# A change to a kernel

A Trainium2 kernel in raw Bass. Each change is traced through the code before it is run; then its result is given, and at the end why.

## The inputs

The reference program's inputs, by name, type and shape:

~~~text
L0_attn_x: float32 [4, 1024, 128]
L0_attn_qkv_w: float32 [384, 128]
L0_attn_temperature: float32 [16, 1, 1]
L0_attn_proj_w: float32 [128, 128]
L0_attn_proj_b: float32 [128]
L0_ffn_weight_q: int8 [128, 128]
L0_ffn_weight_scale: float32 [128]
L0_ffn_bias: float32 [128]
L1_attn_Wq: float32 [128, 128]
L1_attn_Wk: float32 [128, 128]
L1_attn_Wv: float32 [128, 128]
L1_attn_q_gamma: float32 [8]
L1_attn_q_beta: float32 [8]
L1_attn_k_gamma: float32 [8]
L1_attn_k_beta: float32 [8]
L1_attn_Wo: float32 [128, 128]
L1_attn_bo: float32 [128]
L1_ffn_w_gate: int32 [384, 128]
L1_ffn_w_up: int32 [384, 128]
L1_ffn_w_down: int32 [128, 384]
~~~

## The kernel

This version passes the check below. Parts that the changes do not touch are left out, as marked.

~~~python
from contextlib import ExitStack
import numpy as np
import concourse.bass as bass
from concourse import mybir
ALU = mybir.AluOpType
ACT = mybir.ActivationFunctionType
AX = mybir.AxisListType
F32 = mybir.dt.float32
F32R = mybir.dt.float32r
BF16 = mybir.dt.bfloat16
I32 = mybir.dt.int32
I8 = mybir.dt.int8
P = 128
B, S, C = 4, 1024, 128
H, D = 16, 8
GH = 4
GB = H // GH
HR = P // GH
SR = HR // 2
HALF = 512
NH2 = S // HALF
KT = S // P
TC = HALF // P
NCH = B * S // HALF
HID = 384
NJ = HID // P
PARTS = 2
PRODUCTS = PARTS * PARTS
SLOTS = 3
PS = 8
KB = 4
VB = 4
BK = HALF // 32
ACC, SIDE = 6, 7
LN_EPS = 1e-5
MAGIC = float(3 << 22)
RSQRT_SEED = 0x5F1FFFF9
RSQRT_STEP = 0.703952253
BOUND = 60.0
MARGIN = 1.01
NR = GH * TC
CHUNKS = [(0, 0), (0, 1), (0, 2), (0, 3), (1, 0), (0, 4), (1, 1), (0, 5),
          (1, 2), (0, 6), (1, 3), (0, 7), (1, 4), (1, 5), (1, 6), (1, 7)]
PASSES = [(layer, c // NH2, c % NH2, g) for layer, c in CHUNKS for g in range(GB)]
NP = len(PASSES)
def keys_of(layer, qh):
    return HALF * (qh + 1) if layer else S
# ... lines 48 to 69 left out
STEPS = []
# ... lines 71 to 73 left out
NS = len(STEPS)
HOLDS = [[s for s in range(NS) if p_ in [x[0] for x in STEPS[s][1]]] for p_ in range(NP)]
FIRST, LAST_STEP = [x[0] for x in HOLDS], [x[-1] for x in HOLDS]
STEPS = [(*x, FIRST[x[0]] == s, LAST_STEP[x[0]] == s) for s, x in enumerate(STEPS)]
MASKED = [2 * sum(x[3] for x in STEPS[:s + 1]) for s in range(NS)]
def passes_of(layer, c):
    return [p for p, (l, b, qh, g) in enumerate(PASSES) if (l, b * NH2 + qh) == (layer, c)]
def first_slot(p):
    return (2 * FIRST[p] - 3) // 2 if p else 0
LN_UNITS = [("dve", n, 0) for n in ("ln_stats", "ln_aggr", "ln_rs1", "ln_rs2", "ln_out")]
QKT = [("pe", "qkT", 1), ("pe", "qkT", 0)]
PREP = [("pe", "qkv", t) for t in range(TC)] + \
       [("dve", n, 0) for n in ("square", "norms", "rs1", "rs2", "scale")] + QKT
MID = LN_UNITS + \
# ... lines 88 to 92 left out
LAST = LN_UNITS + [("pe", "normT", 0)] + \
# ... lines 94 to 96 left out
CONSTS = [("dve", "weights", 0), ("dve", "centre", 0), ("dve", "rot", 0), ("dve", "rot", 1)]
UNITS = {"prep": PREP, "mid": MID, "last": LAST, "consts": CONSTS}
def lane(name, c):
    return "mid" if (name, c) == ("last", NCH - 2) else name
def norm_number(name, c):
    return c + 1 if name == "mid" or c < NCH - 2 else NCH + 1 if c == NCH - 2 else NCH - 1
TANH_AT = 2
FIRST_KEYS = [("prep", 1, "pe", "firstT", 1), ("prep", 1, "dve", "scale_k", 0), ("prep", 1, "pe", "qkT", 1), ("prep", 1, "dve", "scale_q", 0), ("prep", 1, "pe", "qkT", 0)]
def lanes():
    unit = lambda name, c: [(name, c, *u) for u in UNITS[name]]
    turns = []
    for p in range(1, NP, 2):
        turns.append((None, p, "dve", "turn", p))
        if PASSES[p][3] == GB - 1 and p < NP - 1:
            turns += [(None, p, "dve", "yT", p), (None, p, "pe", "proj", p)]
    return {"p": FIRST_KEYS + [u for c in range(2, NCH) for u in unit("prep", c)],
            "m": [u for c in range(NCH) for u in unit("mid", c)] + unit("last", NCH - 2),
            "l": [u for c in range(NCH - 2) for u in unit("last", c)],
            "c": unit("consts", 0), "t": turns}
ORDER = """
# ... lines 117 to 138 left out
def side_order():
    left = {k: iter(x) for k, x in lanes().items()}
    slots = ORDER.split()
    assert len(slots) == NS + 1
    order = [[next(left[k]) for k in x if k in left] for x in slots]
    assert all(next(x, None) is None for x in left.values())
    return order, {s for s, x in enumerate(slots) if "<" in x}, {s for s, x in enumerate(slots) if "|" in x}
SIDE_ORDER, FRONT, BETWEEN = side_order()
def number_fills():
    out, n = {}, 0
    for name, c, e, what, k in [x for items in SIDE_ORDER for x in items]:
        if e == "pe":
            out[name, c, what, k] = n
            n += 1
    return out
FILL = number_fills()
def slot_of(name, c, what, k):
    for s, items in enumerate(SIDE_ORDER):
        for x in items:
            if (x[0], x[1], x[3], x[4]) == (name, c, what, k):
                return s
    assert (name, c) in (("prep", 0), ("prep", 1), ("last", NCH - 1)), (name, c, what, k)
    return -1 if name == "prep" else NS + 1
def check_order():
    for p, (layer, b, qh, g) in enumerate(PASSES):
        job = ("prep", "mid")[layer]
        if p >= GB:
            for c in range(b * NH2, b * NH2 + (NH2 if layer == 0 else qh + 1)):
                assert slot_of(job, c, "qkT", 0) < first_slot(p) - 1, (p, c)
        for c in range((b + 2) * NH2, min((b + 3) * NH2, NCH)):
            assert slot_of(job, c, "qkv", TC - 1) > LAST_STEP[p - VB] + 4 if p >= VB else True, (p, c)
    outs = [slot_of("last", c, "ln_out_y", 1) for c in range(NCH)]
    assert outs == sorted(outs), outs
check_order()
class Chain:
    def __init__(self, eng, sem):
        self.eng, self.sem, self.n = eng, sem, 0
    def step(self, ins):
        self.n += 1
        ins.then_inc(self.sem, 1)
        return self.n
    def need(self):
        self.eng.wait_ge(self.sem, self.n)
    def link(self, ins):
        self.step(ins)
        self.need()
def bc(ap, shape):
    return ap.to_broadcast(shape)
def rsqrt_first(v, ch, y, x, t):
    ch.link(v.tensor_scalar(y.bitcast(I32), x.bitcast(I32), -0.5, float(RSQRT_SEED), ALU.mult, ALU.add))
    ch.link(v.scalar_tensor_tensor(out=t, in0=y, scalar=-RSQRT_STEP, in1=y, op0=ALU.mult, op1=ALU.mult))
    ch.link(v.tensor_tensor(t, t, x, ALU.mult))
    ch.link(v.scalar_tensor_tensor(out=y, in0=t, scalar=RSQRT_STEP * 2.38924456, in1=y, op0=ALU.add, op1=ALU.mult))
def rsqrt_second(v, ch, y, x, t):
    root = 0.375 ** 0.5
    ch.link(v.scalar_tensor_tensor(out=t, in0=y, scalar=root, in1=y, op0=ALU.mult, op1=ALU.mult))
    ch.link(v.tensor_tensor(t, t, x, ALU.mult))
    ch.link(v.scalar_tensor_tensor(out=t, in0=t, scalar=-1.25 / root, in1=t, op0=ALU.add, op1=ALU.mult))
    ch.link(v.scalar_tensor_tensor(out=y, in0=t, scalar=1.875, in1=y, op0=ALU.add, op1=ALU.mult))
def program(nc, a, ctx):
    sb = lambda n, s, d: ctx.enter_context(nc.sbuf_tensor(n, s, d))
    sem = lambda n: ctx.enter_context(nc.semaphore(n))
    parts_dram = nc.dram_tensor("parts_scratch", (2, 2, B, GB * P, S), F32, kind="Internal").ap()
    shift_dram = nc.dram_tensor("shift_scratch", (GH * PARTS, HALF), F32, kind="Internal").ap()
# ... lines 203 to 222 left out
    k_st = sb("k_st", [P, KB, S], F32R)
# ... lines 224 to 239 left out
    warm = sb("warm", [P, HALF], BF16)
    job = {}
    for name in ("prep", "mid"):
        job[name] = {
            "qkv": sb(f"{name}_qkv", [P, TC, 3 * C], F32),
            "qk": sb(f"{name}_qk", [P, TC, 2 * C], F32), "st": sb(f"{name}_st", [P, 3, TC * 32], F32),
            "part": sb(f"{name}_part", [P, 2, PARTS, HALF], F32R),
        }
# ... lines 248 to 269 left out
    gate_sb = sb("gate_sb", [P, 2, HALF], F32)
    ps = ctx.enter_context(nc.psum_tensor("ps", [P, 8, HALF], F32))
    acc, side = ps[:, ACC, :], ps[:, SIDE, :]
    FIRST_BANK, V_BANK = (5, 4), 5
    side_b = side.bitcast(BF16)[:, 0:HALF]
    def slot(k):
        q = k % SLOTS
        return ps[:, 2 * q:2 * q + 2, :]
    w_in, small_in, late_in = sem("w_in"), sem("small_in"), sem("late_in")
    x_first_in, x_rest_in = sem("x_first_in"), sem("x_rest_in")
    pool_consts, flags_made, late_consts = sem("pool_consts"), sem("flags_made"), sem("late_consts")
    rows_in = [sem(f"rows_in{n}") for n in range(KB)]
    second_rows_in = sem("second_rows_in")
    v_in, more_v_in = sem("v_in"), sem("more_v_in")
    scores_ready = sem("scores_ready")
    probs_ready = sem("probs_ready")
    masked = sem("masked")
    sums_ready = sem("sums_ready")
    sums_turned = sem("sums_turned")
    side_filled, side_read = sem("side_filled"), sem("side_read")
    x_in = [sem(f"x_in{n}") for n in range(2)]
    warm_ready, head_qkv, norms_ready = sem("warm_ready"), sem("head_qkv"), sem("norms_ready")
    tcol_made, first_scaled, first_turned = sem("tcol_made"), sem("first_scaled"), sem("first_turned")
    first_signed, first_made, head_high = sem("first_signed"), sem("first_made"), sem("head_high")
# ... lines 294 to 298 left out
    qkv_copied = sem("qkv_copied")
    v_stored = named("v_stored")
    qk_ready = named("qk_ready")
    parts_ready = sem("parts_ready")
    parts_out = {n: [sem(f"{n}_{x}_out") for x in ("q", "k")] for n in job}
    second_k_out = sem("second_k_out")
    own = {n: sem(f"{n}_own") for n in ("prep", "mid", "last", "turn")}
    xq_ready = sem("xq_ready")
    bias_added = sem("bias_added")
    attn_ready, norm_ready = sem("attn_ready"), {n: sem(f"{n}_norm") for n in tok}
    tanh_ready, out_ready, y_out = sem("tanh_ready"), sem("out_ready"), sem("y_out")
    row_scores, row_read, shift_made = sem("row_scores"), sem("row_read"), sem("shift_made")
    shiftT_ps, shift_copied, shift_own = sem("shiftT_ps"), sem("shift_copied"), sem("shift_own")
    shift_out, shift_in = sem("shift_out"), sem("shift_in")
    POOL_CONSTS = 11
    HEAD_SQUARES = 2
    WARM = 8
    NLATE = 9
    layer_job = ("prep", "mid")
    buffers = lambda name, c: job["mid" if (name, c) == ("prep", 1) else name]
    PAIR = 2 * P
    pair = lambda h: slice(h * PAIR, (h + 1) * PAIR)
    tiles = lambda h: slice(2 * h, 2 * h + 2)
    TURN_BANK, DOWN_BANK = (4, 5), (ACC, SIDE, 0, 1)
    HOLD = (5, 18, 2, 2, 6)
    th_of = lambda j: th[:, 0, :] if j == 0 else th_end[j - 1]
    tiles_of = lambda c: slice((c % NH2) * TC, (c % NH2 + 1) * TC)
    def chunks_needed(layer, b, qh):
        return b * NH2 + (NH2 if layer == 0 else qh + 1)
    def first_rows(eng, p, u, dst, y):
        part = job["prep"]["part"][p * HR:(p + 1) * HR, u, y % PARTS if u else y // PARTS, :]
        eng.dma_start(dst[y:P:PRODUCTS, p, 0:HALF].bitcast(F32), part.bitcast(F32)).then_inc(rows_in[p], 16)
    def parts_sent(eng, name, u, n):
        pools = (name, u) == ("prep", 1) and n > 1
        eng.wait_ge(parts_out[name][u], 16 * PARTS * (n - pools))
        if pools:
            eng.wait_ge(second_k_out, 16 * PARTS)
    def wait_copied(eng, name, c):
        if (name, c) in (("prep", 0), ("prep", 1)):
            eng.wait_ge(qkv_copied, c + 1)
        else:
            eng.wait_ge(side_read, FILL[name, c, "qkv", TC - 1] + 1)
    def send_parts(eng, name, c, u):
        if (name, c) == ("prep", 0):
            eng.wait_ge(parts_ready, 2 - u)
        else:
            eng.wait_ge(side_read, FILL[name, c, "qkT", u] + 1)
        view = parts_dram[layer_job.index(name), u, c // NH2].rearrange("(r y) s -> r y s", y=PRODUCTS)
        for p in range(PARTS):
            y = slice(p, PRODUCTS, PARTS) if u else slice(p * PARTS, (p + 1) * PARTS)
            eng.dma_start(view[:, y, (c % NH2) * HALF:(c % NH2 + 1) * HALF],
                         bc(buffers(name, c)["part"][:, u, p, :].bitcast(F32).unsqueeze(1), [P, PARTS, HALF])
                         ).then_inc(second_k_out if (name, c, u) == ("prep", 1, 1) else parts_out[name][u], 16)
    block = ctx.enter_context(nc.Block())
    @block.sync
    def _(sp):
        def load_x(c):
            if c >= 2:
                wait_copied(sp, "prep", c - 2)
            sp.dma_start(xT[:, c % 2, :], a["xT"][:, c * HALF:(c + 1) * HALF]).then_inc(x_in[c % 2], 16)
        def rows(p, u, dst, cols, done):
            layer, b, qh, g = PASSES[p]
            sp.dma_start(dst.bitcast(F32), parts_dram[layer, u, b, g * P:(g + 1) * P, cols]).then_inc(done, 16)
        def load_rows(p):
            layer, b, qh, g = PASSES[p]
            for u in range(2):
                parts_sent(sp, layer_job[layer], u, chunks_needed(layer, b, qh))
            if p >= KB:
                sp.wait_ge(scores_ready, 2 * (LAST_STEP[p - KB] + 1))
            keys = keys_of(layer, qh)
            rows(p, 1, k_st[:, p % KB, 0:keys], slice(0, keys), rows_in[p % KB])
            rows(p, 0, q_st[:, p % KB, :], slice(qh * HALF, (qh + 1) * HALF), rows_in[p % KB])
        def store_parts(name, c, u):
            send_parts(sp, name, c, u)
        def store_out(c):
            if c == NCH - 1:
                for h in range(2):
                    sp.wait_ge(*((out_act, 1) if h else (out_ready, c + 1)))
                    sp.dma_start(a["out"][c * HALF + h * PAIR:c * HALF + (h + 1) * PAIR, :].rearrange("(t p) c -> p t c", p=P),
                                 yo[:, tiles(h), :]).then_inc(y_out, 16)
                return
            sp.wait_ge(out_ready, c + 1)
            sp.dma_start(a["out"][c * HALF:(c + 1) * HALF, :].rearrange("(t p) c -> p t c", p=P), yo[:]).then_inc(y_out, 16)
# ... lines 382 to 384 left out
        for dst, src in ((w_qkv[1], a["w1_qkv"]),
                         (w_out[:, 0, :], a["w0_proj"]), (w_out[:, 1, :], a["w1_out"]),
                         (w_ffn8[:], a["w0_ffn"]), (w_hid_i[:, 0, :], a["w_gate"]),
                         (w_hid_i[:, 1, :], a["w_up"]),
                         (w_hid_i[:, 2, :].rearrange("p (j c) -> p j c", j=NJ),
                          a["w_down"].rearrange("(j p) c -> p j c", p=P)),
                         (vecs[:].rearrange("p n c -> p (n c)"), a["vecs"].partition_broadcast(P)),
                         (rope[:].rearrange("p t a d -> p t (a d)"), a["rope"].rearrange("(t p) a -> p t a", p=P))):
            sp.dma_start(dst, src).then_inc(late_in, 16)
        load_x(2)
        for u, dst in ((1, k_st), (0, q_st)):
            for low in range(PARTS):
                sp.wait_ge(*((parts_ready, 2 - u) if low else (head_high, 2 - u)))
                for y in range(PRODUCTS):
                    if (y % PARTS if u else y // PARTS) == low:
                        first_rows(sp, 1, u, dst, y)
        sp.wait_ge(flags_made, 1)
        far_scores = sp.value_load(far_any[0:1, 0:1], min_val=0, max_val=1)
        sp.wait_ge(side_read, FILL["prep", 1, "qkT", 1] + 1)
        for y in range(PRODUCTS):
            sp.dma_start(k_st[y:P:PRODUCTS, 1, HALF:S].bitcast(F32),
                         job["mid"]["part"][HR:2 * HR, 1, y % PARTS, :].bitcast(F32)).then_inc(second_rows_in, 16)
        store_parts("prep", 0, 1)
        store_parts("prep", 0, 0)
        store_parts("prep", 1, 0)
        def shift_rows(p):
            sp.wait_ge(shift_copied, p + 1)
            sp.dma_start(shift_dram.rearrange("r (t q) -> (r t) q", q=P), shiftT[:]).then_inc(shift_out, 16)
            sp.wait_ge(shift_out, p * 16 + 16)
            for h in range(GH):
                sp.dma_start(shift_st[h * HR:h * HR + PARTS, p % 2, :].bitcast(F32),
                             shift_dram[h * PARTS:(h + 1) * PARTS, :]).then_inc(shift_in, 16)
        todo = [(first_slot(p), 0, "shifts", p, None) for p in range(NP)]
        for p in range(2, NP):
# ... lines 419 to 431 left out
        def steps(shifted):
            for _, _, what, n, u in todo:
# ... lines 434 to 438 left out
                elif what == "x_all":
                    sp.dma_start(x_all[:, n, :, :], a["x"][n * HALF:(n + 1) * HALF, :]
                                 .rearrange("(t p) c -> p t c", p=P)).then_inc(x_rest_in if n else x_first_in, 16)
                elif what == "x":
                    load_x(n)
# ... lines 444 to 456 left out
    def _(pool):
        g_ = nc.gpsimd
        g_.memset(ident[:], 0.0).then_inc(pool_consts, 1)
        pool.wait_ge(pool_consts, 1)
        g_.affine_select(out=ident[:], in_=ident[:], compare_op=ALU.not_equal, fill=1.0, base=0,
                         pattern=[[-1, P]], channel_multiplier=1).then_inc(pool_consts, 1)
        g_.memset(v_st[:, 0], 0.0).then_inc(pool_consts, 1)
        pool.wait_ge(pool_consts, 3)
        g_.memset(v_st[:, 0, :, :, D:D + 1], 1.0).then_inc(pool_consts, 1)
        def store_v(name, c):
            wait_copied(pool, name, c)
            g_.tensor_copy(v_all[:, layer_job.index(name), c // NH2 % 2, tiles_of(c), :],
                           buffers(name, c)["qkv"][:, :, 2 * C:3 * C]).then_inc(v_stored[name], 1)
        def copy_v(p, t):
            layer, b, qh, g = PASSES[p]
            return g_.tensor_copy(v_st[:, p % VB, t, :, p % 2 * SR:p % 2 * SR + D], v_all[:, layer, b % 2, t, g * GH * D:(g + 1) * GH * D]
                                  .rearrange("p t (h d) -> p t h d", d=D))
        def load_v(p):
            layer, b, qh, g = PASSES[p]
            if p >= VB:
                pool.wait_ge(sums_ready, LAST_STEP[p - VB] + 1)
            pool.wait_ge(v_stored[layer_job[layer]], chunks_needed(layer, b, qh))
            copy_v(p, slice(0, keys_of(layer, qh) // P)).then_inc(v_in, 1)
        def add_bias(p):
            layer, b, qh, g = PASSES[p]
            c = b * NH2 + qh
            if p == GB - 1:
                pool.wait_ge(late_in, 16 * NLATE)
                pool.wait_ge(x_first_in, 16)
            elif p == 2 * GB - 1:
                pool.wait_ge(x_rest_in, 16 * (NCH - 1))
            if layer:
                pool.wait_ge(side_filled, FILL["mid", c, "normT", 0] + 1)
            g_.tensor_tensor(x_all[:, c, :, :], x_all[:, c, :, :], bc(vecs[:, 3 * layer, :].unsqueeze(1), [P, TC, C]),
                             ALU.add).then_inc(bias_added, 1)
        def mask(s):
            for pr in range(2):
                k = 2 * s + pr
                pool.wait_ge(probs_ready, k + 1)
                for x, kt, lo, at, n in STEPS[s][1]:
                    block_ = probs[:, k % PS, :, at:at + P]
                    op = g_.affine_select(out=block_, in_=block_, compare_op=ALU.is_ge, fill=0.0, base=0,
                                          pattern=[[0, 2], [1, P]], channel_multiplier=-1)
                op.then_inc(masked, 1)
        pool.wait_ge(qkv_copied, 1)
        pool.sem_inc(v_stored["prep"], 1)
        pool.wait_ge(pool_consts, 4)
        copy_v(0, slice(0, TC)).then_inc(v_in, 1)
        store_v("prep", 1)
        pool.wait_ge(v_stored["prep"], 2)
        copy_v(0, slice(TC, KT)).then_inc(more_v_in, 1)
        g_.memset(v_st[:, 1:VB], 0.0).then_inc(pool_consts, 1)
        g_.memset(future[:], 0.0).then_inc(pool_consts, 1)
        pool.wait_ge(pool_consts, 6)
        g_.memset(v_st[:, 1:VB:2, :, :, SR + D:SR + D + 1], 1.0).then_inc(pool_consts, 1)
        g_.memset(v_st[:, 2, :, :, D:D + 1], 1.0).then_inc(pool_consts, 1)
        g_.affine_select(out=future[:], in_=future[:], compare_op=ALU.is_ge, fill=-1e38, base=0,
                         pattern=[[-1, P]], channel_multiplier=1).then_inc(pool_consts, 1)
        g_.tensor_copy(ident_b[:], ident[:]).then_inc(pool_consts, 1)
        pool.wait_ge(pool_consts, 10)
        g_.memset(shift_parts[:].bitcast(F32), 0.0).then_inc(pool_consts, 1)
        g_.memset(ones_st[:].bitcast(F32), 1.0).then_inc(pool_consts, 1)
        todo = [(slot_of("prep", 1, "qkT", 1) + 1, 0, "send", 1)] + [(s + 1, 0, "mask", s) for s in range(NS) if STEPS[s][3]]
        for p in range(1, NP):
            layer, b, qh, g = PASSES[p]
            got = [slot_of(layer_job[layer], c, "qkv", TC - 1) for c in range(chunks_needed(layer, b, qh))]
            todo.append((max([LAST_STEP[p - VB] + 3 if p >= VB else 0] + [s + 1 for s in got]), 2, "load", p))
        for name in job:
            for c in range(2 if name == "prep" else 0, NCH):
                todo.append((slot_of(name, c, "qkv", TC - 1) + 1, 1, name, c))
        todo += [(FIRST[p - 1], 3, "bias", p) for p in range(GB - 1, NP, GB)]
        todo.sort(key=lambda x: x[:2])
# ... lines 529 to 540 left out
    def _(act):
        def tanh(c, j):
            act.wait_ge(side_read, FILL["last", c, "gate", j] + 1)
            nc.scalar.activation(th[:, j % 2, :], gate_sb[:, j % 2, :], ACT.Tanh, scale=0.5 / 127).then_inc(tanh_ready, 1)
        def head():
            act.dma_start(w_cols[:, 0:3 * C + 6], a["w0_qkv"]).then_inc(w_in, 16)
            act.dma_start(small[:], a["small"].partition_broadcast(P)).then_inc(small_in, 16)
            def square(n, src, sums_):
                if n:
                    act.wait_ge(norms_ready, n)
                nc.scalar.activation(squares, src, ACT.Square, accum_out=sums_).then_inc(norms_ready, 1)
            act.wait_ge(head_qkv, 1)
            for t in range(TC):
                square(t, ps[:, ACC, t * P:(t + 1) * P], job["prep"]["st"][:, 0, 2 * t:2 * t + 1])
            act.wait_ge(head_qkv, 3)
            nc.scalar.activation(v_all[:, 0, 0, tiles_of(0), :], ps[:, V_BANK, :].rearrange("p (t c) -> p t c", t=TC),
                                 ACT.Copy).then_inc(qkv_copied, 1)
            for t in range(TC):
                act.wait_ge(head_qkv, 4 + t)
                for u in range(2 if t < HEAD_SQUARES else 0):
                    square(TC + 2 * t + u, ps[:, t, u * C:(u + 1) * C], job["mid"]["st"][:, 0, 2 * t + u:2 * t + u + 1])
                if t == HEAD_SQUARES:
                    act.wait_ge(tcol_made, 1)
                    for u in (1, 0):
                        act.wait_ge(first_turned, 2 - u)
                        nc.scalar.activation(first_sign[:, u, :], ps[:, FIRST_BANK[u], :], ACT.Copy,
                                             scale=(sign_q, sign_k)[u]).then_inc(first_signed, 1)
                op = nc.scalar.activation(job["mid"]["qkv"][:, t, :], ps[:, t, 0:3 * C], ACT.Copy)
            op.then_inc(qkv_copied, 1)
        head()
        for s in range(NS):
            p, tiles_, w, m, first, last = STEPS[s]
            for pr in range(2):
                k = 2 * s + pr
                act.wait_ge(scores_ready, k + 1)
                nc.scalar.activation(probs[:, k % PS, :, 0:w], slot(k)[:, :, 0:w], ACT.Exp).then_inc(probs_ready, 1)
            for name, c, e, what, j in SIDE_ORDER[s - TANH_AT] if s >= TANH_AT else []:
                if what == "gate":
                    tanh(c, j)
        for s in range(NS, NS + TANH_AT + 1):
            for name, c, e, what, j in SIDE_ORDER[s - TANH_AT]:
                if what == "gate":
                    tanh(c, j)
        def scaled(t, dst, src):
            return nc.scalar.activation(dst, src, ACT.Identity,
                                        bias=tok["last"]["st"][:, 3, t:t + 1], scale=tok["last"]["st"][:, 2, t:t + 1])
# ... lines 587 to 589 left out
        for h in range(2):
            act.wait_ge(end_turned, h + 1)
            nc.scalar.activation(yTp[:, 0, pair(h)], ps[:, TURN_BANK[h], 0:PAIR], ACT.Copy).then_inc(end_high, 1)
        for j in range(NJ):
            act.wait_ge(end_filled, 2 * j + 1)
# ... lines 595 to 601 left out
    def _(pe):
        mm, tp = nc.tensor.matmul, nc.tensor.transpose
        def turn4(src, dst, idn):
            for t in range(TC):
                last_ = tp(dst[:, t * P:(t + 1) * P], src(t), idn[:])
            return last_
        def hold(n, bank):
            for _ in range(n):
                mm(ps[:, bank, :], warm[:, 0:P], warm[:], start=True, stop=True)
        def quarters(dst, src, w, first=True, last=True):
            for n in range(P // HR):
                row = slice(n * HR, (n + 1) * HR)
                last_ = mm(dst[row, :], src[:, row], w, start=first, stop=last)
            return last_
        def down(k):
            for j in range(NJ):
                last_ = quarters(side[:, k * P:(k + 1) * P], hT[:, j, k * P:(k + 1) * P], w_down[:, j * P:(j + 1) * P],
                                 j == 0, j == NJ - 1)
            return last_
        def end():
# ... lines 622 to 627 left out
            for h in range(2):
                pe.wait_ge(end_attn, h + 1)
                for t in range(2 * h, 2 * h + 2):
                    mm(ps[:, t, 0:P], attn[:, t * P:(t + 1) * P], w_out[:, 1, :], start=False, stop=True).then_inc(end_proj, 1)
            hold(HOLD[1], TURN_BANK[0])
            for t in range(TC):
# ... lines 634 to 644 left out
            for u in range(2):
                part(u, 0, 1).then_inc(end_filled, 1)
            for j in range(1, NJ):
                for u in range(2):
                    part(u, j, 0)
                    part(u, j, 1).then_inc(end_filled, 1)
            residual = lambda t: mm(ps[:, DOWN_BANK[t], 0:P], ident[:], tok["last"]["y1"][:, t, :], start=True, stop=False)
            for t in range(2):
# ... lines 653 to 664 left out
        def stage(name, c, what, k):
            fill = FILL[name, c, what, k]
            pe.wait_ge(*((side_read, fill) if fill else (parts_ready, 2)))
            if what == "proj":
                layer, b, qh, g = PASSES[k]
# ... lines 670 to 696 left out
                    last_ = mm(side, w_hid[:, 0 if what == "gate" else 1, k * P:(k + 1) * P], yTp[:, n, :],
                               start=(n == 0), stop=(n == PARTS - 1))
            elif what == "down":
                last_ = down(k)
            last_.then_inc(side_filled, 1)
        def scores(k, shifted):
            s, tiles_ = k // 2, STEPS[k // 2][1]
            for p in dict.fromkeys(x[0] for x in tiles_):
                if k % 2 == 0 and FIRST[p] == s:
                    pe.wait_ge(*((first_made, 2) if not p else (rows_in[p % KB], 32 * (p // KB + 1) + {0: -32, 1: 32 * PRODUCTS - 32}.get(p % KB, 0))))
                    if shifted:
                        shifts(p)
            if k % 2 == 0 and tiles_[0][0:2] == (0, TC):
                pe.wait_ge(side_read, FILL["prep", 1, "firstT", 1] + 1)
            if k % 2 == 0 and tiles_[0][0:2] == (1, TC):
                pe.wait_ge(second_rows_in, 16 * PRODUCTS)
            if k >= SLOTS:
                pe.wait_ge(probs_ready, k - SLOTS + 1)
            for p, kt, lo, at, n in tiles_:
                for e in range(2):
                    h = k % 2 * 2 + e
                    row = slice(h * HR, (h + 1) * HR)
                    last_ = mm(slot(k)[:, e, at:at + n], k_st[row, p % KB, kt * P:(kt + 1) * P],
                               q_st[row, p % KB, lo:HALF], start=True, stop=not shifted)
                    if shifted:
                        row = slice(h * HR, h * HR + PARTS)
                        last_ = mm(slot(k)[:, e, at:at + n], ones_st[row, :], shift_st[row, p % 2, lo:HALF], start=False, stop=True)
            last_.then_inc(scores_ready, 1)
        def sums(s):
            _, tiles_, w, m, _, _ = STEPS[s]
            for p in dict.fromkeys(x[0] for x in tiles_):
                if FIRST[p] == s:
                    pe.wait_ge(v_in, p + 1)
                    if p and p % 2 == 0:
                        pe.wait_ge(sums_turned, p // 2)
            if not s:
                pe.wait_ge(parts_ready, 2)
            if tiles_[0][0:2] == (0, TC):
                pe.wait_ge(more_v_in, 1)
            if m:
                pe.wait_ge(masked, MASKED[s])
            else:
                pe.wait_ge(probs_ready, 2 * s + 2)
            for x, (p, kt, lo, at, n) in enumerate(tiles_):
                for h in range(GH):
                    last_ = mm(acc[HR * h:HR * (h + 1), lo:HALF], v_st[:, p % VB, kt, h, :],
                               probs[:, (2 * s + h // 2) % PS, h % 2, at:at + n], start=FIRST[p] == s and p % 2 == 0 and x == 0,
                               stop=LAST_STEP[p] == s and p % 2 == 1 and x == len(tiles_) - 1, skip_group_check=True)
            last_.then_inc(sums_ready, 1)
        def shifts(p):
            layer, b, qh, g = PASSES[p]
            k = 2 * FIRST[p]
            if k:
                pe.wait_ge(probs_ready, k)
            if p == 0:
                pe.wait_ge(side_read, FILL["prep", 1, "firstT", 1] + 1)
            elif p == 1:
                pe.wait_ge(second_rows_in, 16 * PRODUCTS)
            if p == 0:
                pe.wait_ge(pool_consts, POOL_CONSTS + 1)
            for r in range(NR):
                h, t = divmod(r, TC)
                if p * NR + r >= 2:
                    pe.wait_ge(row_read, p * NR + r - 1)
                keys = qh * HALF + (t + 1) * P if layer else S
                row = slice(h * HR, (h + 1) * HR)
                for kh in range(-(-keys // HALF)):
                    w = min(HALF, keys - kh * HALF)
                    last_ = mm(ps[:, 2 * (r % 2) + kh, 0:w], q_st[row, p % KB, t * P:(t + 1) * P],
                               k_st[row, p % KB, kh * HALF:kh * HALF + w], start=True, stop=True)
                last_.then_inc(row_scores, 1)
            pe.wait_ge(shift_made, p + 1)
            tp(ps[:, 4, 0:P], shift_parts[:].bitcast(F32).rearrange("p z h a t -> p (z h a t)"), ident[:]).then_inc(shiftT_ps, 1)
            pe.wait_ge(shift_in, 64 * (p + 1))
        def keep_warm(n, bank):
            for _ in range(n):
                mm(ps[:, bank, :], warm[:, 0:P], warm[:], start=True, stop=True)
        pe.wait_ge(warm_ready, 1)
        keep_warm(WARM, 0)
        pe.wait_ge(w_in, 16)
        pe.wait_ge(x_in[0], 16)
        for n, bank in enumerate((ACC, SIDE, V_BANK)):
            for t in range(TC):
                last_ = mm(ps[:, bank, t * P:(t + 1) * P], xT[:, 0, t * P:(t + 1) * P], w_qkv[0][:, n * C:(n + 1) * C],
                           start=True, stop=True)
            last_.then_inc(head_qkv, 1)
        pe.wait_ge(x_in[1], 16)
        for t in range(TC):
            mm(ps[:, t, 0:3 * C], xT[:, 1, t * P:(t + 1) * P], w_qkv[0], start=True, stop=True).then_inc(head_qkv, 1)
        pe.wait_ge(pool_consts, 2)
        pe.wait_ge(qkv_copied, 1)
        for u in (1, 0):
            pe.wait_ge(first_scaled, 2 - u)
            for t in range(TC):
                last_ = tp(ps[:, FIRST_BANK[u], t * P:(t + 1) * P], first_qk[:, t, u, :, :].rearrange("p f y -> p (f y)"), ident[:])
            last_.then_inc(first_turned, 1)
        pe.wait_ge(flags_made, 1)
        far_scores = pe.value_load(far_any[0:1, 0:1], min_val=0, max_val=1)
        pe.wait_ge(qkv_copied, 2)
        def head_turn(u):
            pe.wait_ge(qk_ready["prep"], 2 - u)
            turn4(lambda t: job["prep"]["qk"][:, t, u * C:(u + 1) * C], ps[:, ACC + u, :], ident).then_inc(head_turned, 1)
        def steps(shifted):
            if shifted:
                head_turn(1)
                head_turn(0)
# ... lines 803 to 805 left out
            for k in range(SLOTS):
                scores(k, shifted)
            if not shifted:
                head_turn(1)
                head_turn(0)
            for s in range(NS + 1):
                for k in (2 * s + 3, 2 * s + 4):
                    if k < 2 * NS:
                        scores(k, shifted)
                    if k % 2 and s in BETWEEN:
                        sums(s - 1)
                if s and s not in FRONT and s not in BETWEEN:
                    sums(s - 1)
                for name, c, e, what, k in SIDE_ORDER[s]:
                    if e == "pe" and not (shifted and (name, c, e, what, k) in FIRST_KEYS):
                        stage(name, c, what, k)
                if s in FRONT:
                    sums(s - 1)
            end()
# ... lines 825 to 829 left out
    def _(dve):
# ... lines 831 to 835 left out
        def first_consts():
            v.memset(warm[:], 0.0).then_inc(warm_ready, 1)
            ch = cc
            dve.wait_ge(w_in, 16)
# ... lines 840 to 847 left out
            ch.link(ts(gb[:, :, 0, :], gb[:, :, 0, :], float(D) ** -0.5, None, ALU.mult))
        def flags(part):
            ch = cc
            m = cst[:, 0, :]
# ... lines 852 to 892 left out
        side_t = side.rearrange("p (t c) -> p t c", t=TC)
        def layernorm(name, what, src, dst, done=None):
            ch, s_, bn = chain[name], tok[name]["st"], tok[name]["bn"]
            if what == "ln_stats":
# ... lines 897 to 1052 left out
        def read(name, c, what, k):
# ... lines 1054 to 1078 left out
            elif what == "qkv":
                if k == 0 and c:
                    dve.wait_ge(v_stored[name], c)
                if k == 0 and (name, c) == ("mid", 0):
                    dve.wait_ge(v_stored["prep"], 2)
                v.tensor_copy(job[name]["qkv"][:, k, :], side[:, 0:3 * C]).then_inc(side_read, 1)
                if k == TC - 1:
                    got()
# ... lines 1087 to 1090 left out
            elif what == "qkT":
                part, ch = buffers(name, c)["part"], chain[name]
                if k == 1 and c and (name, c) != ("prep", 1):
                    for u in range(2):
                        parts_sent(dve, name, u, c)
                if k == 1 and (name, c) == ("mid", 0):
                    for u in range(2):
                        parts_sent(dve, "prep", u, 2)
                    dve.wait_ge(second_rows_in, 16 * PRODUCTS)
                if k == 1 and (name, c) == ("prep", 2):
                    dve.wait_ge(rows_in[1], 32 * PRODUCTS)
                if name == "prep" and k == 0:
                    ch.link(ts(part[:, 0, 0, :], side, tcol, None, ALU.mult))
                    stt(out=part[:, 0, 1, :], in0=side, scalar=tcol, in1=part[:, 0, 0, :].bitcast(F32), op0=ALU.mult,
                        op1=ALU.subtract).then_inc(side_read, 1)
                else:
                    ch.link(v.tensor_copy(part[:, k, 0, :], side))
                    tt(part[:, k, 1, :], side, part[:, k, 0, :].bitcast(F32), ALU.subtract).then_inc(side_read, 1)
            elif what == "gate":
                v.tensor_copy(gate_sb[:, k % 2, :], side).then_inc(side_read, 1)
# ... lines 1111 to 1120 left out
        def shifts(p):
            layer, b, qh, g = PASSES[p]
            ch = shift_chain
            if p == 0:
                dve.wait_ge(pool_consts, POOL_CONSTS + 1)
            for r in range(NR):
                h, t = divmod(r, TC)
                dve.wait_ge(row_scores, p * NR + (r + 1))
                keys = qh * HALF + (t + 1) * P if layer else S
                row = ps[:, 2 * (r % 2):2 * (r % 2) + 2, :].rearrange("p a s -> p (a s)")
                if layer:
                    ch.link(tt(row[:, keys - P:keys], row[:, keys - P:keys], future[:], ALU.add))
                v.tensor_reduce(row_max[:, h, t:t + 1], row[:, 0:keys], AX.X, ALU.max,
                                negate=True).then_inc(row_read, 1)
            dve.wait_ge(row_read, (p + 1) * NR)
            m = row_max[:]
            ch.link(v.tensor_copy(shift_parts[:, 0, :, 0, :], m))
            tt(shift_parts[:, 0, :, 1, :], m, shift_parts[:, 0, :, 0, :].bitcast(F32),
               ALU.subtract).then_inc(shift_made, 1)
            dve.wait_ge(shiftT_ps, p + 1)
            ch.link(v.tensor_copy(shiftT[:], ps[0:GH * PARTS * TC, 4, 0:P]))
            dve.sem_inc(shift_copied, 1)
        def units(items):
            for name, c, e, what, k in items:
                read(name, c, what, k) if e == "pe" else piece(name, c, what, k)
        def head():
            ch, part, qk = chain["prep"], job["prep"]["part"], job["prep"]["qk"]
            per = lambda c, k: buffers("prep", c)["st"][:, k, 0:2 * TC].rearrange("p (t u) -> p t u", u=2)
            by_t = lambda x: x.rearrange("p (t c) -> p t c", t=TC)
            roots = lambda c: [rows_norm("prep", c, what) for what in ("rs1", "rs2")]
            dve.wait_ge(head_qkv, 2)
            bn, mv, mean2 = tok["last"]["bn"], tok["last"]["st"][:, 0, :], tok["last"]["st"][:, 1, 0:TC]
            mean, var = mv[:, 0:2 * TC:2], mv[:, 1:2 * TC:2]
            for t in range(TC):
                ch.step(v.bn_stats(bn[:, t, :], by_t(side)[:, t, :]))
            ch.need()
            for t in range(TC):
                ch.step(v.bn_aggr(mv[:, 2 * t:2 * t + 2], bn[:, t, :]))
            ch.need()
            ch.link(stt(out=mean2, in0=mean, scalar=float(C), in1=mean, op0=ALU.mult, op1=ALU.mult))
            ch.link(stt(out=per(0, 0)[:, :, 1], in0=var, scalar=float(C), in1=mean2, op0=ALU.mult, op1=ALU.add))
            dve.wait_ge(norms_ready, TC)
            roots(0)
            for u in (1, 0):
                op = tt(first_qk[:, :, u, :, :], by_t(ps[:, ACC + u, :])[:, :, 0:HR].unsqueeze(3).to_broadcast([P, TC, HR, PRODUCTS]),
                        per(0, 1)[:, :, u].unsqueeze(2).unsqueeze(3).to_broadcast([P, TC, HR, PRODUCTS]), ALU.mult)
                op.then_inc(first_scaled, 1)
            flags(1)
            for u, dst in ((1, k_st[:, 0, 0:HALF]), (0, q_st[:, 0, :])):
                dve.wait_ge(first_signed, 2 - u)
                stt(out=dst, in0=ps[:, FIRST_BANK[u], :], scalar=(low_q, low_k)[u], in1=first_sign[:, u, :].bitcast(F32),
                    op0=ALU.mult, op1=ALU.add).then_inc(first_made, 1)
            for u in (1, 0):
                tt(qk[:, :, u * C:(u + 1) * C], by_t(ps[:, ACC + u, :]), bc(per(0, 1)[:, :, u].unsqueeze(2), [P, TC, C]),
                   ALU.mult).then_inc(qk_ready["prep"], 1)
            dve.wait_ge(head_turned, 1)
            v.tensor_copy(part[:, 1, 0, :], side).then_inc(head_high, 1)
            dve.wait_ge(head_high, 1)
            tt(part[:, 1, 1, :], side, part[:, 1, 0, :].bitcast(F32), ALU.subtract).then_inc(parts_ready, 1)
            dve.wait_ge(head_turned, 2)
            ts(part[:, 0, 0, :], acc, tcol, None, ALU.mult).then_inc(head_high, 1)
            dve.wait_ge(head_high, 2)
            stt(out=part[:, 0, 1, :], in0=acc, scalar=tcol, in1=part[:, 0, 0, :].bitcast(F32), op0=ALU.mult,
                op1=ALU.subtract).then_inc(parts_ready, 1)
            dve.wait_ge(qkv_copied, 2)
            late = slice(HEAD_SQUARES, TC)
            wide = lambda x: x.rearrange("p t (u c) -> p t u c", u=2)
            rest = job["mid"]["sq"][:, late, :]
            ch.link(tt(rest, job["mid"]["qkv"][:, late, 0:2 * C], job["mid"]["qkv"][:, late, 0:2 * C], ALU.mult))
            ch.link(v.tensor_reduce(per(1, 0)[:, late, :], wide(rest), AX.X, ALU.add))
            dve.wait_ge(norms_ready, TC + 2 * HEAD_SQUARES)
            roots(1)
            tt(first_qk[:, :, 1, :, :], job["mid"]["qkv"][:, :, C:C + HR].unsqueeze(3).to_broadcast([P, TC, HR, PRODUCTS]),
               per(1, 1)[:, :, 1].unsqueeze(2).unsqueeze(3).to_broadcast([P, TC, HR, PRODUCTS]), ALU.mult).then_inc(first_scaled, 1)
        first_consts()
        flags(0)
# ... lines 1197 to 1199 left out
        def steps(shifted):
            for s in range(NS + 1):
                if shifted:
                    for p in range(NP):
                        if first_slot(p) == s:
                            shifts(p)
                units([x for x in SIDE_ORDER[s] if x not in FIRST_KEYS])
            end()
# ... lines 1208 to 1216 left out
def rope_table():
    pos = np.arange(S, dtype=np.float32)[:, None]
    di = np.arange(0, D, 2, dtype=np.float32) / np.float32(D)
    theta = pos * np.exp(-di * np.float32(np.log(10000.0)), dtype=np.float32)
    cos = np.repeat(np.cos(theta), 2, axis=1)
    sin = np.repeat(np.sin(theta), 2, axis=1)
    sin[:, :D // 2] *= -1
    return np.ascontiguousarray(np.concatenate([cos, sin], axis=1), dtype=np.float32)
def low_and_sign():
    y = np.arange(P) % PRODUCTS
    low = np.stack([y // PARTS, y % PARTS]).astype(np.float32)
    return np.stack([low[0], 1 - 2 * low[0], low[1], 1 - 2 * low[1]], axis=1)
def rows_by_pass(w):
    return w.reshape(GB, GH, D, C).transpose(1, 0, 2, 3).reshape(P, C)
def kernel(**inputs):
# ... lines 1232 to 1251 left out
    a = {k: nc.dram_tensor("in_" + k, v.shape, mybir.dt.from_np(v.dtype), kind="ExternalInput").ap() for k, v in arrays.items()}
    a["out"] = nc.dram_tensor("out", (B * S, C), F32, kind="ExternalOutput").ap()
# ... lines 1254 to 1258 left out
~~~

## The check

Each version is built for the chip and then run in the instruction-level simulator with its race detector on. The run must end, and the outputs must be finite and agree with the reference within bounds. A version can fail by a data race, a semaphore race, a deadlock, NaN or inf, wrong values, a read of memory that it has not written, or a refusal by the build. The simulator fills memory that was never written with NaN and refuses most reads of bytes that still belong to an earlier tile.

## Change 1, to the kernel above

~~~diff
--- before.py
+++ after.py
@@ -276,10 +276,10 @@
         q = k % SLOTS
         return ps[:, 2 * q:2 * q + 2, :]
     w_in, small_in, late_in = sem("w_in"), sem("small_in"), sem("late_in")
-    x_first_in, x_rest_in = sem("x_first_in"), sem("x_rest_in")
+    x_first_in, x_rest_in, head_copied = sem("x_first_in"), sem("x_rest_in"), sem("head_copied")
     pool_consts, flags_made, late_consts = sem("pool_consts"), sem("flags_made"), sem("late_consts")
     rows_in = [sem(f"rows_in{n}") for n in range(KB)]
-    second_rows_in = sem("second_rows_in")
+    second_rows_in, low_rows_in = sem("second_rows_in"), sem("low_rows_in")
     v_in, more_v_in = sem("v_in"), sem("more_v_in")
     scores_ready = sem("scores_ready")
     probs_ready = sem("probs_ready")
@@ -312,7 +312,7 @@
     shift_out, shift_in = sem("shift_out"), sem("shift_in")
     POOL_CONSTS = 11
     HEAD_SQUARES = 2
-    WARM = 8
+    WARM = (8, 3, 8, (4, 5, 7))
     NLATE = 9
     layer_job = ("prep", "mid")
     buffers = lambda name, c: job["mid" if (name, c) == ("prep", 1) else name]
@@ -325,9 +325,9 @@
     tiles_of = lambda c: slice((c % NH2) * TC, (c % NH2 + 1) * TC)
     def chunks_needed(layer, b, qh):
         return b * NH2 + (NH2 if layer == 0 else qh + 1)
-    def first_rows(eng, p, u, dst, y):
+    def first_rows(eng, p, u, dst, y, done=None):
         part = job["prep"]["part"][p * HR:(p + 1) * HR, u, y % PARTS if u else y // PARTS, :]
-        eng.dma_start(dst[y:P:PRODUCTS, p, 0:HALF].bitcast(F32), part.bitcast(F32)).then_inc(rows_in[p], 16)
+        eng.dma_start(dst[y:P:PRODUCTS, p, 0:HALF].bitcast(F32), part.bitcast(F32)).then_inc(done or rows_in[p], 16)
     def parts_sent(eng, name, u, n):
         pools = (name, u) == ("prep", 1) and n > 1
         eng.wait_ge(parts_out[name][u], 16 * PARTS * (n - pools))
@@ -393,7 +393,7 @@
             sp.dma_start(dst, src).then_inc(late_in, 16)
         load_x(2)
         for u, dst in ((1, k_st), (0, q_st)):
-            for low in range(PARTS):
+            for low in range(PARTS - u):
                 sp.wait_ge(*((parts_ready, 2 - u) if low else (head_high, 2 - u)))
                 for y in range(PRODUCTS):
                     if (y % PARTS if u else y // PARTS) == low:
@@ -498,13 +498,6 @@
                     op = g_.affine_select(out=block_, in_=block_, compare_op=ALU.is_ge, fill=0.0, base=0,
                                           pattern=[[0, 2], [1, P]], channel_multiplier=-1)
                 op.then_inc(masked, 1)
-        pool.wait_ge(qkv_copied, 1)
-        pool.sem_inc(v_stored["prep"], 1)
-        pool.wait_ge(pool_consts, 4)
-        copy_v(0, slice(0, TC)).then_inc(v_in, 1)
-        store_v("prep", 1)
-        pool.wait_ge(v_stored["prep"], 2)
-        copy_v(0, slice(TC, KT)).then_inc(more_v_in, 1)
         g_.memset(v_st[:, 1:VB], 0.0).then_inc(pool_consts, 1)
         g_.memset(future[:], 0.0).then_inc(pool_consts, 1)
         pool.wait_ge(pool_consts, 6)
@@ -516,6 +509,16 @@
         pool.wait_ge(pool_consts, 10)
         g_.memset(shift_parts[:].bitcast(F32), 0.0).then_inc(pool_consts, 1)
         g_.memset(ones_st[:].bitcast(F32), 1.0).then_inc(pool_consts, 1)
+        pool.wait_ge(qkv_copied, 1)
+        pool.sem_inc(v_stored["prep"], 1)
+        pool.wait_ge(pool_consts, POOL_CONSTS + 1)
+        copy_v(0, slice(0, TC)).then_inc(v_in, 1)
+        store_v("prep", 1)
+        pool.wait_ge(v_stored["prep"], 2)
+        copy_v(0, slice(TC, KT)).then_inc(more_v_in, 1)
+        pool.wait_ge(parts_ready, 1)
+        for y in range(1, PRODUCTS, PARTS):
+            first_rows(pool, 1, 1, k_st, y, low_rows_in)
         todo = [(slot_of("prep", 1, "qkT", 1) + 1, 0, "send", 1)] + [(s + 1, 0, "mask", s) for s in range(NS) if STEPS[s][3]]
         for p in range(1, NP):
             layer, b, qh, g = PASSES[p]
@@ -565,8 +568,8 @@
                         act.wait_ge(first_turned, 2 - u)
                         nc.scalar.activation(first_sign[:, u, :], ps[:, FIRST_BANK[u], :], ACT.Copy,
                                              scale=(sign_q, sign_k)[u]).then_inc(first_signed, 1)
-                op = nc.scalar.activation(job["mid"]["qkv"][:, t, :], ps[:, t, 0:3 * C], ACT.Copy)
-            op.then_inc(qkv_copied, 1)
+                nc.scalar.activation(job["mid"]["qkv"][:, t, :], ps[:, t, 0:3 * C], ACT.Copy).then_inc(
+                    qkv_copied if t == TC - 1 else head_copied, 1)
         head()
         for s in range(NS):
             p, tiles_, w, m, first, last = STEPS[s]
@@ -703,7 +706,9 @@
             s, tiles_ = k // 2, STEPS[k // 2][1]
             for p in dict.fromkeys(x[0] for x in tiles_):
                 if k % 2 == 0 and FIRST[p] == s:
-                    pe.wait_ge(*((first_made, 2) if not p else (rows_in[p % KB], 32 * (p // KB + 1) + {0: -32, 1: 32 * PRODUCTS - 32}.get(p % KB, 0))))
+                    pe.wait_ge(*((first_made, 2) if not p else (rows_in[p % KB], 32 * (p // KB + 1) + {0: -32, 1: 32 * PRODUCTS - 64}.get(p % KB, 0))))
+                    if p == 1:
+                        pe.wait_ge(low_rows_in, 16 * PARTS)
                     if shifted:
                         shifts(p)
             if k % 2 == 0 and tiles_[0][0:2] == (0, TC):
@@ -772,7 +777,7 @@
             for _ in range(n):
                 mm(ps[:, bank, :], warm[:, 0:P], warm[:], start=True, stop=True)
         pe.wait_ge(warm_ready, 1)
-        keep_warm(WARM, 0)
+        keep_warm(WARM[0], 0)
         pe.wait_ge(w_in, 16)
         pe.wait_ge(x_in[0], 16)
         for n, bank in enumerate((ACC, SIDE, V_BANK)):
@@ -783,6 +788,7 @@
         pe.wait_ge(x_in[1], 16)
         for t in range(TC):
             mm(ps[:, t, 0:3 * C], xT[:, 1, t * P:(t + 1) * P], w_qkv[0], start=True, stop=True).then_inc(head_qkv, 1)
+        keep_warm(WARM[1], FIRST_BANK[1])
         pe.wait_ge(pool_consts, 2)
         pe.wait_ge(qkv_copied, 1)
         for u in (1, 0):
@@ -790,6 +796,8 @@
             for t in range(TC):
                 last_ = tp(ps[:, FIRST_BANK[u], t * P:(t + 1) * P], first_qk[:, t, u, :, :].rearrange("p f y -> p (f y)"), ident[:])
             last_.then_inc(first_turned, 1)
+        pe.wait_ge(head_copied, 1)
+        keep_warm(WARM[2], 0)
         pe.wait_ge(flags_made, 1)
         far_scores = pe.value_load(far_any[0:1, 0:1], min_val=0, max_val=1)
         pe.wait_ge(qkv_copied, 2)
@@ -812,6 +820,9 @@
                 for k in (2 * s + 3, 2 * s + 4):
                     if k < 2 * NS:
                         scores(k, shifted)
+                    if k in WARM[3]:
+                        pe.wait_ge(parts_ready, 1)
+                        keep_warm(2, SIDE)
                     if k % 2 and s in BETWEEN:
                         sums(s - 1)
                 if s and s not in FRONT and s not in BETWEEN:
@@ -1098,7 +1109,8 @@
                         parts_sent(dve, "prep", u, 2)
                     dve.wait_ge(second_rows_in, 16 * PRODUCTS)
                 if k == 1 and (name, c) == ("prep", 2):
-                    dve.wait_ge(rows_in[1], 32 * PRODUCTS)
+                    dve.wait_ge(rows_in[1], 32 * PRODUCTS - 32)
+                    dve.wait_ge(low_rows_in, 16 * PARTS)
                 if name == "prep" and k == 0:
                     ch.link(ts(part[:, 0, 0, :], side, tcol, None, ALU.mult))
                     stt(out=part[:, 0, 1, :], in0=side, scalar=tcol, in1=part[:, 0, 0, :].bitcast(F32), op0=ALU.mult,
~~~

### Trace

1. The hunks, in order.
 - New semaphores `head_copied` and `low_rows_in`.
 - `WARM` becomes `(8, 3, 8, (4, 5, 7))`.
 - `first_rows` takes a `done` semaphore.
 - SP drops the low rows of u=1 for pass 1.
 - Pool's `v_st` copies for pass 0 move after all constant memsets, and Pool then issues two DMAs into `k_st[:, 1]`.
 - ACT's copies of banks 0 to 3 increment `head_copied` for t=0..2 and `qkv_copied` for t=3.
 - PE's wait for pass 1 becomes 96 on `rows_in[1]` plus 32 on `low_rows_in`.
 - PE adds warm matmuls into bank 4, bank 0 and SIDE (bank 7).
 - DVE's wait before `prep` 2 changes likewise.

2. DMA split. For u=1 SP runs `range(PARTS - u)`, so low=0, and `y % PARTS == 0` gives y=0,2: two DMAs. For u=0 it runs low=0,1, giving y=0,1 and then y=2,3: four DMAs. That makes six, or 96 on `rows_in[1]`. Pool runs `range(1, 4, 2)`: y=1,3, which are exactly the rows SP dropped, 32 on `low_rows_in`.
 PE at p=1 waits 32 + 128 - 64 = 96 and then `16 * PARTS` = 32. At p=5 it waits 64 + 64 = 128, which is 96 plus two row loads of 16. DVE waits `32 * PRODUCTS - 32` = 96 and then 32. Every threshold is the full total, so no partial DMA count can satisfy one early. The Trainium skill's DMA page says only the full 16 per DMA means the data landed, and these waits respect that.

3. Who writes the source before Pool reads it? `first_rows(pool, 1, 1, k_st, y, low_rows_in)` reads `part[32:64, 1, 1, :]`. DVE writes that with `tt(part[:, 1, 1, :], ...)`, whose completion increments `parts_ready` to 1, and Pool waits for 1. The rewrite at `prep` 2 is guarded by the new DVE wait; `prep` 1 writes the `mid` buffer. Reuse of `k_st` slot 1 by p=5 follows `scores_ready` of pass 1, whose scores waited on both semaphores. Source and destination are both viewed as F32, so no cast occurs. The destinations y=0,2 and y=1,3 are disjoint partitions.

4. Pool constants. Counts: `ident` 1 and 2, `v_st[:, 0]` memset 3, ones 4, `v_st[:, 1:VB]` 5, `future` 6; wait 6; then 7 to 10; wait 10; `shift_parts` 11, `ones_st` 12. The moved block waits `POOL_CONSTS + 1` = 12, which is reachable and covers the former wait for 4. `copy_v(0, ...)` therefore follows both memsets of slot 0, and later `load_v` copies follow the memsets of slots 1 to 3. The `qkv_copied` 1, `sem_inc` and `store_v` sequence moves together with its waits.

5. Can Pool's new `parts_ready` wait form a cycle? It needs PE's `head_turn(1)`. On the unshifted path PE first runs scores 0 to 2, which need `first_made` and no `probs_ready`. Pool has by then issued everything of its own that head code is printed to wait on: `pool_consts` 2 and, for the shifted path, 12. No printed cycle exists. `flags` is partly left out.

6. `head_copied`. ACT at t=0 runs two squares on bank 0, then the copy that increments to 1. PE waits for 1, then writes bank 0 with eight warm matmuls. Could a square still be reading bank 0? The Trainium skill's PSUM page says ScalarE's queue is strict FIFO; the squares precede the copy there, and the copy reads the same bank after them. ACT then moves to banks 1 to 3, which are different banks, so no bank conflict follows. Scores 0 later write bank 0 from PE with `start=True`, after `qkv_copied` 2. The single increment of `qkv_copied` by t=3 remains, so its total is still 2. Only one threshold of `head_copied` is waited on, and one engine increments it.

7. Bank 4. `keep_warm(WARM[1], FIRST_BANK[1])` writes bank 4 before the u=1 transposes overwrite all 512 columns from the same engine. The printed head code has no earlier reader of bank 4; ACT's V read is in bank 5.

8. SIDE. In `steps`, s=0 has k=3,4; s=1 has k=5,6; s=2 has k=7,8. Warm matmuls therefore land after scores 4, 5 and 7. The wait is `parts_ready` 1, incremented by DVE's last head read of `side`, so the first trip is closed. `head_turn(0)` writes `acc`, bank 6, not 7.

9. For k=5 and k=7, could a side fill already be there? `stage` increments `side_filled` and waits on `side_read` only for the previous fill, so a PE item in `SIDE_ORDER[0]` or `[1]` would be overwritten while DVE might read it. `ORDER` is left out. PE waits for `firstT` at the step whose first tile is (0, TC). If pass 0 ran its eight key tiles consecutively, that step would be 4, k=8, `firstT` would have to sit in slot 0 or 1, and the warm matmul at k=7 would race.

10. Step order is also left out (`pair_steps`, the `STEPS` lines). Printed hints favour alternating halves of passes 0 and 1. `HOLDS` collects steps per pass without assuming adjacency; `acc` is shared by an even and an odd pass; (1, TC) has its own `second_rows_in` wait; and the shifted path excludes all of `FIRST_KEYS` from the slots, fitting `shifts(1)` needing second-half rows early. With halves alternating, (0, TC) is step 8, k=16, and `firstT` may come after s=2. The hazard remains open but is not shown.

11. Shifted path. `shifts(0)` waits `shift_made`. If the unseen lines have DVE read `FIRST_KEYS` before its step loop, its reads precede that increment on the same engine. Other fills in slots 0 and 1 are again unseen.

12. Weighing. Counts, DMA ownership, constant order and banks 0 and 4 all close. The riskiest new access is the write to SIDE after scores 5 and 7; `pe.wait_ge(parts_ready, 1)` closes it only if no fill is issued in slots 0 and 1, which the hints on step order support. The forecast is a pass, with a data race on bank 7 as the main alternative.

Verdict before the run: it passes the check (chance of passing: 66 in 100).

### Result

The version passed the check.

## Why change 1 passed

A near version failed with a data race:

~~~text
PsumBankConflict: PSUM bank conflict (core 0): PE WRITE(ps) and the earlier Activation READ(ps) both use PSUM bank 0, partitions 0-31, and nothing orders them: the earlier instruction is Activation instruction #10 and engine PE is only synchronized with Activation instructions through #7.
Prior Instruction I-2185 : ACT Activation out=[dt.float32@mid_qkv_set:[[1536, 128], [1, 384]]] in=[dt.float32@ps_set:[[4096, 128], [1, 384]], 0, 1, 0] func=ActivationFunctionType.Copy 
[cut]
~~~

From that version to this one (the hunks that bear on the fault; 5 others are left out):

~~~diff
--- before.py
+++ after.py
@@ -277,8 +277,8 @@
         return ps[:, 2 * q:2 * q + 2, :]
     w_in, small_in, late_in = sem("w_in"), sem("small_in"), sem("late_in")
-    x_first_in, x_rest_in = sem("x_first_in"), sem("x_rest_in")
+    x_first_in, x_rest_in, head_copied = sem("x_first_in"), sem("x_rest_in"), sem("head_copied")
     pool_consts, flags_made, late_consts = sem("pool_consts"), sem("flags_made"), sem("late_consts")
     rows_in = [sem(f"rows_in{n}") for n in range(KB)]
-    second_rows_in = sem("second_rows_in")
+    second_rows_in, low_rows_in = sem("second_rows_in"), sem("low_rows_in")
     v_in, more_v_in = sem("v_in"), sem("more_v_in")
     scores_ready = sem("scores_ready")
@@ -569,6 +569,6 @@
                         nc.scalar.activation(first_sign[:, u, :], ps[:, FIRST_BANK[u], :], ACT.Copy,
                                              scale=(sign_q, sign_k)[u]).then_inc(first_signed, 1)
-                op = nc.scalar.activation(job["mid"]["qkv"][:, t, :], ps[:, t, 0:3 * C], ACT.Copy)
-            op.then_inc(qkv_copied, 1)
+                nc.scalar.activation(job["mid"]["qkv"][:, t, :], ps[:, t, 0:3 * C], ACT.Copy).then_inc(
+                    qkv_copied if t == TC - 1 else head_copied, 1)
         head()
         for s in range(NS):
@@ -795,6 +797,6 @@
                 last_ = tp(ps[:, FIRST_BANK[u], t * P:(t + 1) * P], first_qk[:, t, u, :, :].rearrange("p f y -> p (f y)"), ident[:])
             last_.then_inc(first_turned, 1)
-        for n in range(WARM[2]):
-            mm(ps[:, n % TC, 3 * C:HALF], warm[:, 0:P], warm[:, 0:P], start=True, stop=True)
+        pe.wait_ge(head_copied, 1)
+        keep_warm(WARM[2], 0)
         pe.wait_ge(flags_made, 1)
         far_scores = pe.value_load(far_any[0:1, 0:1], min_val=0, max_val=1)
~~~

The near version broke in the warm-up after the head transposes, where PE wrote a bank that ACT could still be emptying. The near version ran `mm(ps[:, n % TC, 3 * C:HALF], ...)` over banks 0 to 3, with no wait on ACT later than `pe.wait_ge(qkv_copied, 1)`.

Its message names a PE write and ACT's Copy into `mid_qkv`, 384 columns from bank 0, which is the t=0 copy. Counting ACT's two DMAs, four squares, the V copy and two more squares makes the V copy #7 and this copy #10. That fits "synchronized ... through #7"; the numbering is inferred.

The columns, 384 to 511 against 0 to 383, are disjoint. The deciding rule, in the message and in the Trainium skill's PSUM page, goes by bank and quadrant, not by address.

Here the t=0 copy increments `head_copied`, PE runs `pe.wait_ge(head_copied, 1)`, and `keep_warm(WARM[2], 0)` writes bank 0 alone. Banks 1 to 3, which ACT may still be reading, are left until `pe.wait_ge(qkv_copied, 2)`. The t=3 copy still gives `qkv_copied` its second increment. On a chip the near version's unordered pair could raise `PSUM_COLLISION`; not run.

The trace in hindsight. The forecast was right. Step 6 decided it: it ties the write to bank 0 to `head_copied` 1 and notes that ACT then moves to banks 1 to 3. The name `pair_steps` in step 10 stands in no printed line.

Recounted: 96 and 32 for pass 1, 128 for p=5, `pool_consts` 12, warm matmuls after scores 4, 5 and 7.

Step 12 put the main risk at SIDE; the near run broke at bank 0, which step 6 had closed.

Steps 9 to 11 rested on the left-out `ORDER` and step lists, with a guess that halves alternate. The pass shows that the checked run met no conflict on bank 7, but does not show which step order holds.

To carry over. When filler matmuls are added to a PSUM bank that another engine is emptying, check for a wait on that engine's last read of the same bank; disjoint columns do not separate the two accesses.
